# A change to a kernel

A Trainium2 kernel in raw Bass. Each change is traced through the code before it is run; then its result is given, and at the end why.

## The inputs

From the reference program:

~~~python
kernel_name = 'mk_adj_resnorm_d1_adj_r2_dda808'
_drawn_inputs = setup_inputs
def setup_inputs(seed: int=0):
    np.random.seed(seed)
    _w = jnp.asarray
    def _rec_inputs():
        import jax
        import jax.numpy as jnp
        _gk = jax.random.key(seed)
        x = -0.001003 + 1 * jax.random.normal(jax.random.fold_in(_gk, 1), (64, 128, 384), jnp.float32)
        _a = jax.random.bernoulli(jax.random.fold_in(_gk, 2), 0.0625, (64, 128, 128))
        _a = jnp.logical_or(_a, jnp.swapaxes(_a, -1, -2))
        _a = jnp.logical_or(_a, jnp.eye(128, dtype=bool))
        adj = _a.astype(jnp.int32)
        return (x, adj)
    x, adj = _rec_inputs()
    def _L0_gnn_setup():
        import jax, jax.numpy as jnp
        import numpy as np
        B, L, H = (8, 128, 384)
        R = 128
        NUM_REL = 80
        NUM_BASE = NUM_REL // 2
        key = jax.random.key(seed)
        ks = jax.random.split(key, 12)
        s = 0.02
        E = jax.random.normal(ks[3], (NUM_REL, R), jnp.float32) * s
        E = E.at[0].set(0.0)
        return {'hidden_states': jax.random.normal(ks[0], (B, L, H), jnp.float32), 'heads': jax.random.randint(ks[1], (B, L, L), 0, 2), 'rels': jax.random.randint(ks[2], (B, L, L), 0, NUM_BASE), 'E': E, 'Wadj': jax.random.normal(ks[4], (H, H), jnp.float32) * s, 'badj': jnp.zeros((H,), jnp.float32), 'Wrev': jax.random.normal(ks[5], (H, H), jnp.float32) * s, 'brev': jnp.zeros((H,), jnp.float32), 'Wself': jax.random.normal(ks[6], (H, H), jnp.float32) * s, 'bself': jnp.zeros((H,), jnp.float32), 'Wr': jax.random.normal(ks[7], (H, R), jnp.float32) * s, 'br': jnp.zeros((H,), jnp.float32), 'Wrr': jax.random.normal(ks[8], (H, R), jnp.float32) * s, 'brr': jnp.zeros((H,), jnp.float32)}
    _L0_gnn_all = _L0_gnn_setup()
    _L0_gnn_in = {k: v for k, v in _L0_gnn_all.items() if k in ('E', 'Wadj', 'badj', 'Wrev', 'brev', 'Wself', 'bself', 'Wr', 'br', 'Wrr', 'brr')}
    del _L0_gnn_all
    return {'x': x, 'adj': adj, 'L0_gnn_E': _L0_gnn_in['E'], 'L0_gnn_Wadj': _L0_gnn_in['Wadj'], 'L0_gnn_badj': _L0_gnn_in['badj'], 'L0_gnn_Wrev': _L0_gnn_in['Wrev'], 'L0_gnn_brev': _L0_gnn_in['brev'], 'L0_gnn_Wself': _L0_gnn_in['Wself'], 'L0_gnn_bself': _L0_gnn_in['bself'], 'L0_gnn_Wr': _L0_gnn_in['Wr'], 'L0_gnn_br': _L0_gnn_in['br'], 'L0_gnn_Wrr': _L0_gnn_in['Wrr'], 'L0_gnn_brr': _L0_gnn_in['brr']}
def setup_inputs(seed=0):
    import zlib
    import numpy as np
    out = dict(_drawn_inputs(seed))
    spreads = {'L0_gnn_badj': (0.0, 0.1),
     'L0_gnn_brev': (0.0, 0.1),
     'L0_gnn_bself': (0.0, 0.1),
     'L0_gnn_br': (0.0, 0.1),
     'L0_gnn_brr': (0.0, 0.1)}
    factors = {}
    for name, (base, spread) in spreads.items():
        noise = np.random.default_rng([zlib.crc32(name.encode()), seed]).standard_normal(out[name].shape)
        drawn = base * np.exp(spread * noise) if base else spread * noise
        out[name] = jnp.asarray(drawn.astype(out[name].dtype))
    for name, factor in factors.items():
        out[name] = (out[name] * factor).astype(out[name].dtype)
    return out
~~~

## The kernel

This version passes the check below. Parts that the changes do not touch are left out, as marked.

~~~python
from contextlib import ExitStack
import concourse.bass as bass
from concourse import mybir
fp32 = mybir.dt.float32
fp32r = mybir.dt.float32r
i32 = mybir.dt.int32
ALU = mybir.AluOpType
ACT = mybir.ActivationFunctionType
AX = mybir.AxisListType
B, N, H = 64, 128, 384
R = 128
NUM_REL, NUM_BASE = 80, 40
P = 128
HC = H // P
G = 4
NG = B // G
UNROLL = 2 * G
ITERS = B // UNROLL
EPS = 1e-5
# ... lines 20 to 48 stand in the diff
    with ExitStack() as ctx:
        def sb(name, shape, dt=fp32):
            return ctx.enter_context(nc.sbuf_tensor(name, shape, dt))
        def sem(name):
# ... lines 53 to 59 stand in the diff
        w_nb = sb("w_nb", [P, HC, H])
        nb_hi = sb("nb_hi", [P, HC, H], fp32r)
# ... lines 62 to 73 stand in the diff
        adj_in = [sb(f"adj_in{s}", [P, G, N], i32) for s in range(2)]
        a_r = [sb(f"a_r{s}", [P, G, N], fp32r) for s in range(2)]
        t_sum = [sb(f"t_sum{s}", [P, G, H]) for s in range(2)]
        y_out = [sb(f"y_out{s}", [P, G, H]) for s in range(2)]
        factors = [sb(f"factors{s}", [KB, G, N], fp32r) for s in range(2)]
        deg = [sb(f"deg{s}", [P, G]) for s in range(2)]
        inv_deg = [sb(f"inv_deg{s}", [P, G]) for s in range(2)]
# ... lines 81 to 87 left out
        odd_scratch = sb("odd_scratch", [P, G, N])
        x_hi = [sb(f"x_hi{s}", [P, HC * N], fp32r) for s in range(2)]
        x_lo = [sb(f"x_lo{s}", [P, HC * N], fp32r) for s in range(2)]
# ... lines 91 to 94 left out
        odd = sb("odd", [P, 2])
        odd_sum = sb("odd_sum", [P, 1])
        verdict = sb("verdict", [P, 1])
        flag = sb("flag", [1, 1], i32)
# ... lines 99 to 109 left out
        g_z = [sb(f"g_z{s}", [P, H]) for s in range(2)]
        g_t = sb("g_t", [P, H])
        g_stats = sb("g_stats", [P, 6])
        g_mv = sb("g_mv", [P, 5])
# ... lines 114 to 119 stand in the diff
        ps_z = banks[2:4]
        ps_s = banks[4:6]
        ps_c = banks[6:8]
# ... lines 123 to 138 stand in the diff
        xt_done = sem("xt_done")
        x_hi_done = sem("x_hi_done")
        x_lo_done = sem("x_lo_done")
        z_done = sem("z_done")
# ... lines 143 to 145 left out
        ctx_done = sem("ctx_done")
        resid_done = sem("resid_done")
        s_done = sem("s_done")
        t_done = sem("t_done")
        stats_done = sem("stats_done")
        y_done = sem("y_done")
        cast_done = sem("cast_done")
        at_done = sem("at_done")
        odd_done = sem("odd_done")
        odd_summed = sem("odd_summed")
        deg_row_done = sem("deg_row_done")
        factors_done = sem("factors_done")
        deg_done = sem("deg_done")
        deg_max_done = sem("deg_max_done")
        inv_deg_done = sem("inv_deg_done")
        moments_done = sem("moments_done")
        var_eps_done = sem("var_eps_done")
        root_done = sem("root_done")
# ... lines 164 to 173 stand in the diff
        g_act = sem("g_act")
        g_stored = sem("g_stored")
        class At:
            def __init__(self, it, k):
                self.it, self.k = it, k
                self.fixed = isinstance(it, int)
                self.slot, self.j, self.gslot = k % 2, k % G, (k // G) % 2
            def __add__(self, n):
# ... lines 182 to 187 stand in the diff
                return self.it * (UNROLL // G) + (self.k // G + 1 + n)
            def group_exists(self, n=0):
                return not self.fixed or 0 <= self.it * (UNROLL // G) + self.k // G + n < NG
            def transfers(self, n=0):
                return self.it * 16 + 16 * ((self.k // G + n) // 2 + 1)
        def wait(eng, s, count):
            if not isinstance(count, int) or count > 0:
                eng.wait_ge(s, count)
        def run_steps(eng, step, first, last):
            for k in range(first, UNROLL):
                step(At(0, k))
            with eng.Fori(1, ITERS - 1) as it:
                for k in range(UNROLL):
                    step(At(it, k))
            for k in range(last + 1 - UNROLL * (ITERS - 1)):
                step(At(ITERS - 1, k))
        G_COUNTED, G_COPIED, G_VAR, G_DVE = 22, 26, 37, 43
        block = ctx.enter_context(nc.Block())
# ... lines 206 to 214 stand in the diff
                s = at.gslot
                loads, stores = at.group_exists(2), at.group_exists(-1)
                to_load = at.group(1) if at.fixed else sp.snap(at.group(1))
                to_store = at.group(-2) if at.fixed else sp.snap(at.group(-2))
                if loads:
                    wait(sp, cast_done, at.group())
                    wait(sp, deg_done, at.group())
                    sp.dma_start(adj_in[s][:, :, :], dram(adj_groups, to_load)).then_inc(adj_loaded[s], 16)
                    wait(sp, resid_done, at.graphs(G - 1))
                    sp.dma_start(x_in[s][:, :, :], dram(x_groups, to_load)).then_inc(x_loaded[s], 16)
                if stores:
                    wait(sp, y_done, at.graphs(-1))
# ... lines 227 to 265 stand in the diff
                        last = nc.tensor.transpose(ps_xt[:, c * N:(c + 1) * N],
                                                   x_in[nxt.gslot][:, nxt.j, c * P:(c + 1) * P], ident)
                    last.then_inc(xt_done, 1)
                prev = at + -1
                if prev.exists():
                    wait(pe, z_hi_done, prev.graphs())
                    wait(pe, ctx_done, prev.graphs(-2))
                    a = a_r[prev.gslot][:, prev.j, :]
                    nc.tensor.matmul(ps_c[prev.slot][:, 0:H], a, z_hi[prev.slot][:, :], start=True, stop=False)
# ... lines 275 to 323 stand in the diff
                    for c in range(HC):
                        nc.tensor.transpose(banks[0][:, c * N:(c + 1) * N], gx[:, c * P:(c + 1) * P], ident)
                    nc.tensor.transpose(banks[1][:, 0:N], g_a[:, :], ident).then_inc(g_pe, 1)
                    pe.wait_ge(g_dve, b * G_DVE + G_COUNTED)
                    for s in range(2):
                        nc.tensor.transpose(banks[2 + s][0:NUM_REL + 1, 0:N], g_cnt[s][:, :], ident)
                    for s, w in enumerate((w_adj, w_rev)):
# ... lines 331 to 337 stand in the diff
                    nc.tensor.matmul(banks[6][:, 0:H], g_at[:, :], g_z[0][:, :], start=True, stop=True)
                    nc.tensor.matmul(banks[7][:, 0:H], g_a[:, :], g_z[1][:, :], start=True, stop=True)
# ... lines 340 to 366 stand in the diff
                    if done.j == 0:
                        wait(act, rstd_done, done.group())
                        wait(act, shift_done, done.group())
                        wait(act, stored[done.gslot], done.transfers(-2))
                    nc.scalar.activation(y_out[done.gslot][:, done.j, :], t_sum[done.gslot][:, done.j, :],
                                         ACT.Identity, bias=shift[done.gslot][:, done.j:done.j + 1],
                                         scale=rstd[done.gslot][:, done.j:done.j + 1]).then_inc(y_done, 1)
                if at.j == 2 and at.group_exists(-1):
                    s = 1 - at.gslot
                    wait(act, var_eps_done, at.group(-1))
                    nc.scalar.activation(root[s][:, :], var_eps[s][:, :], ACT.Sqrt).then_inc(root_done, 1)
                if at.exists():
                    wait(act, z_done, at.graphs())
                    wait(act, c_done, at.graphs(-2))
                    nc.scalar.copy(z_hi[at.slot][:, :], ps_z[at.slot][:, 0:H]).then_inc(z_hi_done, 1)
                nxt = at + 1
                if nxt.exists():
# ... lines 384 to 389 stand in the diff
                    if prev.j == 0:
                        wait(act, inv_deg_done, prev.group())
                    wait(act, resid_done, prev.graphs(-2))
                    nc.scalar.activation(ctx_sb[prev.slot][:, :], ps_c[prev.slot][:, 0:H], ACT.Copy,
                                         scale=inv_deg[prev.gslot][:, prev.j:prev.j + 1]).then_inc(ctx_done, 1)
            run_steps(act, step, -1, B - 1 + NORM_LAG)
            act.wait_ge(flag_ready, 1)
# ... lines 397 to 401 left out
        def _(pool):
            def step(at):
                cast = at.j == 0 and at.group_exists(1)
                s, nxt, prev = 1 - at.gslot, at + G, at + -1
                if cast:
                    wait(pool, adj_loaded[s], nxt.transfers())
                    wait(pool, c_done, at.graphs(-1))
                    wait(pool, odd_done, at.group(-1))
                if prev.exists():
                    wait(pool, t_done, prev.graphs(-2))
                    wait(pool, ctx_done, prev.graphs())
                    nc.gpsimd.tensor_tensor(resid[prev.slot][:, :], ctx_sb[prev.slot][:, :],
                                            x_in[prev.gslot][:, prev.j, :], ALU.add).then_inc(resid_done, 1)
                if cast:
                    nc.gpsimd.tensor_copy(a_r[s][:, :, :], adj_in[s][:, :, :]).then_inc(cast_done, 1)
            run_steps(pool, step, -4, B)
        def general(dve, b):
# ... lines 419 to 433 left out
            v(g_tmp[:, :], g_at[:, :], float(NUM_BASE), float(NUM_REL - 1), ALU.add, ALU.min)
            v(g_idx[:, 1, :], g_at[:, :], 0.0, None, ALU.is_gt)
            link(nc.vector.tensor_tensor(g_idx[:, 1, :], g_idx[:, 1, :], g_tmp[:, :], ALU.mult))
# ... lines 437 to 443 stand in the diff
                link(nc.vector.tensor_reduce(g_cnt[s][:, NUM_REL:NUM_REL + 1], a[:, :], AX.X, ALU.add))
                d = g_cnt[s][:, NUM_REL:NUM_REL + 1]
                v(g_inv[:, s:s + 1], d, 0.0, None, ALU.is_le)
# ... lines 447 to 476 left out
            v(g_ln[:, 5:6], g_ln[:, 4:5], -0.5, 1.5, ALU.mult, ALU.add)
            link(nc.vector.tensor_tensor(g_ln[:, 6:7], g_ln[:, 5:6], g_ln[:, 2:3], ALU.mult))
            v(g_y[:, :], g_t[:, :], g_mv[:, 0:1], g_ln[:, 6:7], ALU.subtract, ALU.mult)
# ... lines 480 to 505 stand in the diff
                    s = old.gslot
                    wait(dve, resid_done, old.graphs())
                    wait(dve, s_done, old.graphs())
                    wait(dve, y_done, old.graphs(-UNROLL - min(old.k, 0)))
                    nc.vector.tensor_tensor(t_sum[s][:, old.j, :], ps_s[old.slot][:, 0:H], resid[old.slot][:, :],
                                            ALU.add).then_inc(t_done, 1)
                if at.exists():
                    wait(dve, z_hi_done, at.graphs())
                    nc.vector.tensor_tensor(z_lo[at.slot][:, :], ps_z[at.slot][:, 0:H],
                                            z_hi[at.slot][:, :].bitcast(fp32), ALU.subtract).then_inc(z_lo_done, 1)
                nxt = at + 1
                if nxt.exists():
                    wait(dve, x_hi_done, nxt.graphs())
                    wait(dve, s_done, nxt.graphs(-2))
                    nc.vector.tensor_tensor(x_lo[nxt.slot][:, :], ps_xt[:, 0:HC * N],
                                            x_hi[nxt.slot][:, :].bitcast(fp32), ALU.subtract).then_inc(x_lo_done, 1)
                if old.exists():
                    wait(dve, t_done, old.graphs())
                    nc.vector.bn_stats(stats[old.gslot][:, old.j, :],
                                       t_sum[old.gslot][:, old.j, :]).then_inc(stats_done, 1)
                if at.j == 0 and at.group_exists():
                    s = at.gslot
                    wait(dve, at_done, at.group())
                    nc.vector.scalar_tensor_tensor(out=odd_scratch[:, :, :],
                                                   in0=ps_chk[:, :].rearrange("p (j n) -> p j n", j=G), scalar=0.0,
                                                   in1=a_r[s][:, :, :].bitcast(fp32), op0=ALU.is_gt,
# ... lines 532 to 537 stand in the diff
                    s = 1 - at.gslot
                    wait(dve, stats_done, at.graphs(-2))
                    m, st, steps = moments[s], stats[s], 5 * at.group(-1)
                    nc.vector.tensor_tensor(m[:, 0, :], st[:, :, 1], st[:, :, 4], ALU.add).then_inc(moments_done, 1)
                    nc.vector.tensor_tensor(m[:, 1, :], st[:, :, 1], st[:, :, 4], ALU.subtract).then_inc(moments_done, 1)
                    nc.vector.tensor_tensor(m[:, 2, :], st[:, :, 2], st[:, :, 5], ALU.add).then_inc(moments_done, 1)
                    wait(dve, moments_done, steps - 3)
                    nc.vector.tensor_tensor(m[:, 3, :], m[:, 1, :], m[:, 1, :], ALU.mult).then_inc(moments_done, 1)
                    wait(dve, moments_done, steps - 2)
                    nc.vector.tensor_scalar(m[:, 4, :], m[:, 2, :], 1.0 / H, EPS, ALU.mult, ALU.add).then_inc(moments_done, 1)
                    wait(dve, moments_done, steps)
                    nc.vector.scalar_tensor_tensor(out=var_eps[s][:, :], in0=m[:, 3, :], scalar=0.25, in1=m[:, 4, :],
                                                   op0=ALU.mult, op1=ALU.add).then_inc(var_eps_done, 1)
                if at.j == 2 and at.group_exists(-1):
                    s = 1 - at.gslot
                    w, steps = newton[s], 4 * at.group(-1)
                    wait(dve, root_done, at.group(-1))
                    nc.vector.reciprocal(w[:, 0, :], root[s][:, :]).then_inc(newton_done, 1)
                    wait(dve, newton_done, steps - 3)
# ... lines 557 to 560 left out
                    nc.vector.tensor_scalar(w[:, 3, :], w[:, 2, :], -0.5, 1.5, ALU.mult, ALU.add).then_inc(newton_done, 1)
                    wait(dve, newton_done, steps)
                    nc.vector.tensor_tensor(rstd[s][:, :], w[:, 3, :], w[:, 0, :], ALU.mult).then_inc(rstd_done, 1)
# ... lines 564 to 590 stand in the diff
           L0_gnn_Wr, L0_gnn_br, L0_gnn_Wrr, L0_gnn_brr):
    import numpy as np
# ... lines 593 to 605 stand in the diff
               for name, a in arrays.items()}
    out = nc.dram_tensor("out", (B, N, H), fp32, kind="ExternalOutput").ap()
    graph_layer(nc, out=out, **tensors)
    return run_bass_kernel_spmd(nc, [arrays], core_ids=[0]).results[0]["out"]
~~~

## The check

Each version is built for the chip and then run in the instruction-level simulator with its race detector on. The run must end, and the outputs must be finite and agree with the reference within bounds. A version can fail by a data race, a semaphore race, a deadlock, NaN or inf, wrong values, a read of memory that it has not written, or a refusal by the build. The simulator fills memory that was never written with NaN and refuses most reads of bytes that still belong to an earlier tile. The race detector takes semaphore waits and drains, with what follows from them, as order. Queue order serves between TensorE's matmuls and transposes, except in the row-tile case below; on another engine it does not order a compute instruction's write after an earlier compute instruction's read, whatever the distance. It also counts as data races, when nothing orders them, two engines on one PSUM bank and 32-partition quadrant, reads included; two matmuls from different row tiles of one tiling mode into one bank and quadrant; and two Pool instructions in which different Q7 cores both read or both write the same 16 partitions, the cores being counted from each operand's start partition. A wait on an engine's compute instruction covers its earlier compute instructions. Most reads of SBUF or PSUM bytes last written under another tensor's name are refused, padding included.

## Change 1, to the kernel above

~~~diff
--- before.py
+++ after.py
@@ -20,29 +20,25 @@
 NORM_LAG = 7
 KB = 64
 LOW = 32
-C_ID, C_IOTA = 0, P
-C_SEL_R = C_IOTA + NUM_REL
-C_SEL_RR = C_SEL_R + KB
-C_SEL_B = C_SEL_RR + KB
-C_LIM = C_SEL_B + KB
-C_ONE = C_LIM + 2
-C_END = C_ONE + P
+C_ID = 0
+C_SEL = C_ID + P
+C_LIM = C_SEL + KB
+C_END = C_LIM + 2
+R_E, R_WR, R_WRR, R_END = 0, NUM_REL, NUM_REL + H, NUM_REL + 2 * H
+B_ADJ, B_REV, B_SELF, B_R, B_RR = range(5)
 def constants():
     import numpy as np
     t = np.zeros((P, C_END), np.float32)
     t[:, C_ID:C_ID + P] = np.eye(P)
-    t[:, C_IOTA:C_IOTA + NUM_REL] = np.arange(NUM_REL)
-    t[:, C_ONE:C_ONE + P] = 1.0
     for m in (0, LOW):
-        t[[1, NUM_REL], C_SEL_R + m] = 1.0
-        t[[NUM_BASE + 1, NUM_REL], C_SEL_RR + m] = 1.0
-        t[2, C_SEL_B + m + 1] = 1.0
-        t[[0, 1], C_SEL_B + m + 2] = 1.0
+        t[[B_R, B_RR], C_SEL + m] = 1.0
+        t[B_SELF, C_SEL + m + 1] = 1.0
+        t[[B_ADJ, B_REV], C_SEL + m + 2] = 1.0
         t[m, C_LIM:C_LIM + 2] = 0.0, N
         t[m + 1, C_LIM:C_LIM + 2] = 1.0, 1.0
         t[m + 2, C_LIM:C_LIM + 2] = 0.0, 1.0
-    return t
-def graph_layer(nc, x, adj, ET, WadjT, badj, WrevT, brev, WselfT, bself, WrT, br, WrrT, brr, table, out):
+    return t, np.tile(np.arange(NUM_REL, dtype=np.float32), (P, 1))
+def graph_layer(nc, x, adj, WadjT, WrevT, WselfT, rel_weights, bias_rows, table, count_to_80, out):
     x_groups = x.rearrange("(g e) i h -> g i e h", e=G)
     adj_groups = adj.rearrange("(g e) i j -> g i e j", e=G)
     out_groups = out.rearrange("(g e) i h -> g i e h", e=G)
@@ -53,7 +49,9 @@
             return ctx.enter_context(nc.semaphore(name))
         tab = sb("tab", [P, C_END])
         ident = tab[:, C_ID:C_ID + P]
+        ones = sb("ones", [P, P])
         ones_r = sb("ones_r", [P, P], fp32r)
+        ident_r = sb("ident_r", [P, P], fp32r)
         w_adj = sb("w_adj", [P, HC, H])
         w_rev = sb("w_rev", [P, HC, H])
         w_self = sb("w_self", [P, HC, H])
@@ -62,12 +60,9 @@
         nb_lo = sb("nb_lo", [P, HC, H], fp32r)
         self_hi = sb("self_hi", [P, HC, H], fp32r)
         self_lo = sb("self_lo", [P, HC, H], fp32r)
-        e_t = sb("e_t", [R, NUM_REL])
-        wr_t = sb("wr_t", [R, H])
-        wrr_t = sb("wrr_t", [R, H])
-        ew_r = sb("ew_r", [NUM_REL + 1, H])
-        ew_rr = sb("ew_rr", [NUM_REL + 1, H])
-        biases = sb("biases", [3, H])
+        rel = sb("rel", [R, R_END])
+        e_sel = sb("e_sel", [R, 2, KB])
+        biases = sb("biases", [5, H])
         bias_all = sb("bias_all", [KB, H], fp32r)
         bias_rhs = sb("bias_rhs", [KB, H], fp32r)
         x_in = [sb(f"x_in{s}", [P, G, H]) for s in range(2)]
@@ -114,6 +109,9 @@
         g_ln = sb("g_ln", [P, 8])
         g_y = sb("g_y", [P, H])
         g_bias = sb("g_bias", [1, 3, H])
+        g_iota = sb("g_iota", [P, NUM_REL])
+        ew_r = sb("ew_r", [NUM_REL + 1, H])
+        ew_rr = sb("ew_rr", [NUM_REL + 1, H])
         banks = [ctx.enter_context(nc.psum_tensor(f"bank{i}", [P, 512], fp32)) for i in range(8)]
         ps_xt = banks[0]
         ps_chk = banks[1]
@@ -123,16 +121,19 @@
         table_in = sem("table_in")
         nb_w_in = sem("nb_w_in")
         self_w_in = sem("self_w_in")
-        rel_w_in = sem("rel_w_in")
+        rel_in = sem("rel_in")
+        first_x_loaded = sem("first_x_loaded")
         x_loaded = [sem(f"x_loaded{s}") for s in range(2)]
         adj_loaded = [sem(f"adj_loaded{s}") for s in range(2)]
         stored = [sem(f"stored{s}") for s in range(2)]
-        setup_dve = sem("setup_dve")
-        nb_split = sem("nb_split")
-        self_split = sem("self_split")
+        nb_sum_done = sem("nb_sum_done")
+        nb_hi_done = sem("nb_hi_done")
+        nb_lo_done = sem("nb_lo_done")
         self_hi_done = sem("self_hi_done")
-        ones_ready = sem("ones_ready")
-        ew_ready = sem("ew_ready")
+        self_lo_done = sem("self_lo_done")
+        consts_ready = sem("consts_ready")
+        e_sel_zero = sem("e_sel_zero")
+        e_sel_ready = sem("e_sel_ready")
         bias_summed = sem("bias_summed")
         bias_hi_done = sem("bias_hi_done")
         bias_ready = sem("bias_ready")
@@ -164,15 +165,18 @@
         newton_done = sem("newton_done")
         rstd_done = sem("rstd_done")
         shift_done = sem("shift_done")
-        verdict_steps = sem("verdict_steps")
+        odd_cleared = sem("odd_cleared")
         verdict_ready = sem("verdict_ready")
         verdict_summed = sem("verdict_summed")
         flag_ready = sem("flag_ready")
+        g_moved = sem("g_moved")
+        g_setup_pe = sem("g_setup_pe")
+        g_setup_dve = sem("g_setup_dve")
+        last_stored = sem("last_stored")
         g_loaded = sem("g_loaded")
         g_pe = sem("g_pe")
         g_dve = sem("g_dve")
         g_act = sem("g_act")
-        g_stored = sem("g_stored")
         class At:
             def __init__(self, it, k):
                 self.it, self.k = it, k
@@ -182,6 +186,8 @@
                 return At(self.it, self.k + n)
             def exists(self):
                 return not self.fixed or 0 <= UNROLL * self.it + self.k < B
+            def is_graph(self, b):
+                return self.fixed and UNROLL * self.it + self.k == b
             def graphs(self, n=0):
                 return self.it * UNROLL + (self.k + 1 + n)
             def group(self, n=0):
@@ -206,9 +212,13 @@
         @block.sync
         def _(sp):
             sp.dma_start(tab[:, :], table).then_inc(table_in, 16)
-            for g in range(2):
-                sp.dma_start(x_in[g][:, :, :], x_groups[g]).then_inc(x_loaded[g], 16)
-                sp.dma_start(adj_in[g][:, :, :], adj_groups[g]).then_inc(adj_loaded[g], 16)
+            sp.dma_start(x_in[0][:, 0:1, :], x_groups[0][:, 0:1, :]).then_inc(first_x_loaded, 16)
+            sp.dma_start(adj_in[0][:, :, :], adj_groups[0]).then_inc(adj_loaded[0], 16)
+            sp.dma_start(x_in[0][:, 1:G, :], x_groups[0][:, 1:G, :]).then_inc(x_loaded[0], 16)
+            sp.dma_start(rel[:, :], rel_weights).then_inc(rel_in, 16)
+            sp.dma_start(biases[:, :], bias_rows).then_inc(rel_in, 16)
+            sp.dma_start(adj_in[1][:, :, :], adj_groups[1]).then_inc(adj_loaded[1], 16)
+            sp.dma_start(x_in[1][:, :, :], x_groups[1]).then_inc(x_loaded[1], 16)
             def step(at):
                 if at.j:
                     return
@@ -227,39 +237,63 @@
                     sp.dma_start(dram(out_groups, to_store), y_out[1 - s][:, :, :]).then_inc(stored[1 - s], 16)
             def dram(t, i):
                 return t[i] if isinstance(i, int) else t[bass.ds(i, 1)].squeeze(0)
-            run_steps(sp, step, 0, B)
+            run_steps(sp, step, 0, B - 1)
+            for j in range(G):
+                b = B - G + j
+                sp.wait_ge(y_done, b + 1)
+                sp.dma_start(out[b], y_out[(NG - 1) % 2][:, j, :]).then_inc(last_stored, 16)
+            sp.wait_ge(flag_ready, 1)
+            general_needed = sp.value_load(flag[0:1, 0:1], min_val=0, max_val=P) > 0
             for s in range(2):
-                sp.wait_ge(stored[s], 16 * NG // 2)
-            sp.wait_ge(flag_ready, 1)
-            with sp.If(sp.value_load(flag[0:1, 0:1], min_val=0, max_val=P) > 0):
+                sp.wait_ge(stored[s], 16 * len(range(s, NG - 1, 2)))
+            sp.wait_ge(last_stored, 16 * G)
+            with sp.If(general_needed):
+                sp.dma_start(g_iota[:, :], count_to_80).then_inc(g_moved, 16)
+                for dst, row in ((ew_r[NUM_REL:NUM_REL + 1, :], B_R), (ew_rr[NUM_REL:NUM_REL + 1, :], B_RR),
+                                 (g_bias[:, 0, :], B_ADJ), (g_bias[:, 1, :], B_REV), (g_bias[:, 2, :], B_SELF)):
+                    sp.dma_start(dst, bias_rows[row:row + 1, :]).then_inc(g_moved, 16)
                 with sp.Fori(0, B) as b:
-                    sp.wait_ge(g_stored, b * 16)
+                    sp.wait_ge(g_moved, b * 16 + 16 * 6)
                     sp.dma_start(gx[:, :], x[bass.ds(b, 1)].squeeze(0)).then_inc(g_loaded, 16)
                     sp.dma_start(gadj[:, :], adj[bass.ds(b, 1)].squeeze(0)).then_inc(g_loaded, 16)
                     sp.wait_ge(g_dve, (b + 1) * G_DVE)
-                    sp.dma_start(out[bass.ds(b, 1)].squeeze(0), g_y[:, :]).then_inc(g_stored, 16)
-                sp.wait_ge(g_stored, B * 16)
+                    sp.dma_start(out[bass.ds(b, 1)].squeeze(0), g_y[:, :]).then_inc(g_moved, 16)
+                sp.wait_ge(g_moved, B * 16 + 16 * 6)
         @block.tensor
         def _(pe):
-            def products(bank, rhs_hi, rhs_lo, x_slot, more=None):
-                terms = [(x_hi, rhs_hi), (x_hi, rhs_lo), (x_lo, rhs_hi)]
+            def products(bank, slot, w_hi, w_lo, before, closed):
+                terms = [(x_hi, w_hi), (x_hi, w_lo), (x_lo, w_hi)]
                 for n, (lhs, rhs) in enumerate(terms):
-                    if lhs is x_lo and more is not None:
-                        more()
                     for c in range(HC):
-                        last = nc.tensor.matmul(bank[:, 0:H], lhs[x_slot][:, c * N:(c + 1) * N], rhs[:, c, :],
-                                                start=(n == 0 and c == 0), stop=(n == len(terms) - 1 and c == HC - 1))
+                        before(n, c)
+                        last = nc.tensor.matmul(bank[:, 0:H], lhs[slot][:, c * N:(c + 1) * N], rhs[:, c, :],
+                                                start=(n == 0 and c == 0),
+                                                stop=(closed and n == len(terms) - 1 and c == HC - 1))
                 return last
+            def degree_rows(of):
+                wait(pe, cast_done, of.group())
+                wait(pe, odd_done, of.group(-1))
+                nc.tensor.matmul(ps_chk[:, :], ones_r[:, :], a_r[of.gslot][:, :, :],
+                                 start=True, stop=True).then_inc(deg_row_done, 1)
             def step(at):
                 g = at.gslot
                 if at.exists():
                     wait(pe, x_hi_done, at.graphs())
                     wait(pe, z_lo_done, at.graphs(-2))
-                    products(ps_z[at.slot], nb_hi, nb_lo, at.slot,
-                             lambda: wait(pe, x_lo_done, at.graphs())).then_inc(z_done, 1)
+                    def before(term, c):
+                        if at.is_graph(0) and term == 0:
+                            wait(pe, nb_hi_done, c + 1)
+                        if at.is_graph(0) and term == 1:
+                            wait(pe, nb_lo_done, c + 1)
+                        if term == 2 and c == 0:
+                            wait(pe, x_lo_done, at.graphs())
+                    products(ps_z[at.slot], at.slot, nb_hi, nb_lo, before, True).then_inc(z_done, 1)
                 nxt = at + 1
                 if nxt.exists():
-                    if nxt.j == 0:
+                    if nxt.is_graph(0):
+                        wait(pe, table_in, 16)
+                        wait(pe, first_x_loaded, 16)
+                    elif nxt.j == 0 or nxt.is_graph(1):
                         wait(pe, x_loaded[nxt.gslot], nxt.transfers())
                     wait(pe, x_lo_done, nxt.graphs(-1))
                     for c in range(HC):
@@ -275,49 +309,50 @@
                     wait(pe, z_lo_done, prev.graphs())
                     nc.tensor.matmul(ps_c[prev.slot][:, 0:H], a, z_lo[prev.slot][:, :],
                                      start=False, stop=True).then_inc(c_done, 1)
-                if at.j == 0 and at.group_exists():
-                    wait(pe, factors_done, at.group())
-                    for j in range(G):
-                        last = nc.tensor.transpose(ps_chk[:, j * N:(j + 1) * N], a_r[g][:, j, :].bitcast(fp32), ident)
-                    last.then_inc(at_done, 1)
-                if at.j == 2 and at.group_exists(1):
-                    wait(pe, cast_done, at.group(1))
-                    wait(pe, odd_done, at.group())
-                    nc.tensor.matmul(ps_chk[:, :], ones_r[:, :], a_r[1 - g][:, :, :],
-                                     start=True, stop=True).then_inc(deg_row_done, 1)
+                if at.j == 2 and at.group_exists(1) and not at.is_graph(-2):
+                    degree_rows(at + G)
                 if at.exists():
                     wait(pe, t_done, at.graphs(-2))
+                    if at.is_graph(1):
+                        wait(pe, bias_ready, 2)
+                    def before(term, c):
+                        if at.is_graph(0) and term == 0:
+                            wait(pe, self_hi_done, c + 1)
+                        if at.is_graph(0) and term == 1:
+                            wait(pe, self_lo_done, c + 1)
+                    bank = ps_s[at.slot]
+                    products(bank, at.slot, self_hi, self_lo, before, False)
+                    if at.is_graph(0):
+                        pe.wait_ge(e_sel_ready, 2)
+                        pe.wait_ge(rel_in, 32)
+                        bias_bank = ps_s[1][0:KB, 0:H]
+                        nc.tensor.matmul(bias_bank, e_sel[:, 0, :], rel[:, R_WR:R_WR + H], start=True, stop=False)
+                        nc.tensor.matmul(bias_bank, e_sel[:, 1, :], rel[:, R_WRR:R_WRR + H], start=False, stop=False)
+                        nc.tensor.matmul(bias_bank, tab[0:5, C_SEL:C_SEL + KB], biases[:, :],
+                                         start=False, stop=True).then_inc(bias_summed, 1)
+                        degree_rows(at)
+                    if at.is_graph(0):
+                        wait(pe, bias_ready, 2)
                     if at.j == 0:
                         wait(pe, factors_done, at.group())
-                    bank = ps_s[at.slot]
-                    nc.tensor.matmul(bank[:, 0:H], factors[g][:, at.j, :], bias_rhs[:, :], start=True, stop=False)
-                    for n, (lhs, rhs) in enumerate([(x_hi, self_hi), (x_hi, self_lo), (x_lo, self_hi)]):
-                        for c in range(HC):
-                            last = nc.tensor.matmul(bank[:, 0:H], lhs[at.slot][:, c * N:(c + 1) * N], rhs[:, c, :],
-                                                    start=False, stop=(n == 2 and c == HC - 1))
-                    last.then_inc(s_done, 1)
-            pe.wait_ge(rel_w_in, 16 * 10)
-            nc.tensor.matmul(ps_z[0][0:NUM_REL, 0:H], e_t[:, :], wr_t[:, :], start=True, stop=True)
-            nc.tensor.matmul(ps_z[1][0:NUM_REL, 0:H], e_t[:, :], wrr_t[:, :],
-                             start=True, stop=True).then_inc(setup_dve, 1)
-            pe.wait_ge(ew_ready, 2)
-            pe.wait_ge(table_in, 16)
-            nc.tensor.matmul(ps_s[0][0:KB, 0:H], tab[0:NUM_REL + 1, C_SEL_R:C_SEL_R + KB], ew_r[:, :],
-                             start=True, stop=False)
-            nc.tensor.matmul(ps_s[0][0:KB, 0:H], tab[0:NUM_REL + 1, C_SEL_RR:C_SEL_RR + KB], ew_rr[:, :],
-                             start=False, stop=False)
-            nc.tensor.matmul(ps_s[0][0:KB, 0:H], tab[0:3, C_SEL_B:C_SEL_B + KB], biases[:, :],
-                             start=False, stop=True).then_inc(bias_summed, 1)
-            pe.wait_ge(ones_ready, 1)
-            pe.wait_ge(bias_ready, 2)
-            pe.wait_ge(nb_split, 2)
-            pe.wait_ge(self_split, 1)
+                    nc.tensor.matmul(bank[:, 0:H], factors[g][:, at.j, :], bias_rhs[:, :],
+                                     start=False, stop=True).then_inc(s_done, 1)
+                if at.j == 0 and at.group_exists():
+                    for j in range(G):
+                        last = nc.tensor.matmul(ps_chk[:, j * N:(j + 1) * N], a_r[g][:, j, :], ident_r[:, :],
+                                                start=True, stop=True)
+                    last.then_inc(at_done, 1)
+            pe.wait_ge(consts_ready, 2)
             run_steps(pe, step, -2, B)
             pe.wait_ge(verdict_ready, 1)
-            nc.tensor.matmul(ps_chk[0:1, 0:1], verdict[:, 0:1], tab[:, C_ONE:C_ONE + 1],
+            nc.tensor.matmul(ps_chk[0:1, 0:1], verdict[:, 0:1], ones[:, 0:1],
                              start=True, stop=True).then_inc(verdict_summed, 1)
             pe.wait_ge(flag_ready, 1)
             with pe.If(pe.value_load(flag[0:1, 0:1], min_val=0, max_val=P) > 0):
+                for s, w in enumerate((R_WR, R_WRR)):
+                    nc.tensor.matmul(banks[2 + s][0:NUM_REL, 0:H], rel[:, R_E:R_E + NUM_REL], rel[:, w:w + H],
+                                     start=True, stop=True).then_inc(g_setup_pe, 1)
+                pe.wait_ge(g_setup_dve, 2)
                 with pe.Fori(0, B) as b:
                     pe.wait_ge(g_loaded, (b + 1) * 32)
                     pe.wait_ge(g_dve, b * G_DVE + 1)
@@ -331,7 +366,7 @@
                         for c in range(HC):
                             nc.tensor.matmul(banks[4 + s][:, 0:H], g_xt[:, c * N:(c + 1) * N], w[:, c, :],
                                              start=(c == 0), stop=False)
-                        last = nc.tensor.matmul(banks[4 + s][:, 0:H], tab[0:1, C_ONE:C_ONE + P], g_bias[:, s, :],
+                        last = nc.tensor.matmul(banks[4 + s][:, 0:H], ones[0:1, :], g_bias[:, s, :],
                                                 start=False, stop=True)
                     last.then_inc(g_pe, 1)
                     pe.wait_ge(g_dve, b * G_DVE + G_COPIED)
@@ -340,27 +375,24 @@
                     for c in range(HC):
                         nc.tensor.matmul(banks[0][:, 0:H], g_xt[:, c * N:(c + 1) * N], w_self[:, c, :],
                                          start=(c == 0), stop=False)
-                    nc.tensor.matmul(banks[0][:, 0:H], tab[0:1, C_ONE:C_ONE + P], g_bias[:, 2, :],
+                    nc.tensor.matmul(banks[0][:, 0:H], ones[0:1, :], g_bias[:, 2, :],
                                      start=False, stop=False)
                     nc.tensor.matmul(banks[0][:, 0:H], g_cnt_t[0][:, :], ew_r[:, :], start=False, stop=False)
                     nc.tensor.matmul(banks[0][:, 0:H], g_cnt_t[1][:, :], ew_rr[:, :],
                                      start=False, stop=True).then_inc(g_pe, 1)
         @block.scalar
         def _(act):
-            act.dma_start(w_adj[:, :, :], WadjT.rearrange("(c p) o -> p c o", p=P)).then_inc(nb_w_in, 16)
-            act.dma_start(w_rev[:, :, :], WrevT.rearrange("(c p) o -> p c o", p=P)).then_inc(nb_w_in, 16)
-            for dst, src in ((e_t[:, :], ET), (wr_t[:, :], WrT), (wrr_t[:, :], WrrT),
-                             (ew_r[NUM_REL:NUM_REL + 1, :], br), (ew_rr[NUM_REL:NUM_REL + 1, :], brr),
-                             (biases[0:1, :], badj), (biases[1:2, :], brev), (biases[2:3, :], bself)):
-                act.dma_start(dst, src).then_inc(rel_w_in, 16)
-            for s, src in enumerate((badj, brev)):
-                act.dma_start(g_bias[:, s, :], src).then_inc(rel_w_in, 16)
-            act.dma_start(g_bias[:, 2, :], bself).then_inc(self_w_in, 16)
-            act.dma_start(w_self[:, :, :], WselfT.rearrange("(c p) o -> p c o", p=P)).then_inc(self_w_in, 16)
-            act.wait_ge(bias_summed, 1)
-            nc.scalar.copy(bias_all[:, :], ps_s[0][0:KB, 0:H]).then_inc(bias_hi_done, 1)
-            act.wait_ge(self_w_in, 32)
-            nc.scalar.copy(self_hi[:, :, :], w_self[:, :, :]).then_inc(self_hi_done, 1)
+            by_chunk = "(c p) o -> p c o"
+            act.dma_start(w_adj[:, :, :], WadjT.rearrange(by_chunk, p=P)).then_inc(nb_w_in, 16)
+            act.dma_start(w_rev[:, :, :], WrevT.rearrange(by_chunk, p=P)).then_inc(nb_w_in, 16)
+            act.dma_start(w_self[:, :, :], WselfT.rearrange(by_chunk, p=P)).then_inc(self_w_in, 16)
+            def high_parts():
+                for c in range(HC):
+                    act.wait_ge(nb_sum_done, c + 1)
+                    nc.scalar.copy(nb_hi[:, c, :], w_nb[:, c, :]).then_inc(nb_hi_done, 1)
+                act.wait_ge(self_w_in, 16)
+                for c in range(HC):
+                    nc.scalar.copy(self_hi[:, c, :], w_self[:, c, :]).then_inc(self_hi_done, 1)
             def step(at):
                 done = at + -NORM_LAG
                 if done.exists():
@@ -384,6 +416,11 @@
                     wait(act, xt_done, nxt.graphs())
                     wait(act, s_done, nxt.graphs(-2))
                     nc.scalar.copy(x_hi[nxt.slot][:, :], ps_xt[:, 0:HC * N]).then_inc(x_hi_done, 1)
+                if at.is_graph(-1):
+                    high_parts()
+                if at.is_graph(0):
+                    act.wait_ge(bias_summed, 1)
+                    nc.scalar.copy(bias_all[:, :], ps_s[1][0:KB, 0:H]).then_inc(bias_hi_done, 1)
                 prev = at + -1
                 if prev.exists():
                     wait(act, c_done, prev.graphs())
@@ -437,7 +474,7 @@
             for s, a in enumerate((g_a, g_at)):
                 def over_c(t):
                     return t.unsqueeze(1).to_broadcast([P, NUM_REL, N])
-                iota = tab[:, C_IOTA:C_IOTA + NUM_REL].unsqueeze(2).to_broadcast([P, NUM_REL, N])
+                iota = g_iota[:, :].unsqueeze(2).to_broadcast([P, NUM_REL, N])
                 link(nc.vector.tensor_tensor(g_hot[:, :, :], over_c(g_idx[:, s, :]), iota, ALU.is_equal))
                 link(nc.vector.tensor_tensor(g_hot[:, :, :], g_hot[:, :, :], over_c(a[:, :]), ALU.mult))
                 link(nc.vector.tensor_reduce(g_cnt[s][:, 0:NUM_REL], g_hot[:, :, :], AX.X, ALU.add))
@@ -480,26 +517,50 @@
             assert n[0] == G_DVE
         @block.vector
         def _(dve):
-            nc.vector.memset(odd_sum[:, :], 0.0).then_inc(verdict_steps, 1)
+            nc.vector.memset(odd_sum[:, :], 0.0).then_inc(odd_cleared, 1)
+            nc.vector.memset(ones[:, :], 1.0).then_inc(odd_cleared, 1)
+            nc.vector.memset(e_sel[:, :, :], 0.0).then_inc(e_sel_zero, 1)
+            dve.wait_ge(odd_cleared, 2)
+            nc.vector.tensor_copy(ones_r[:, :], ones[:, :]).then_inc(consts_ready, 1)
             dve.wait_ge(table_in, 16)
-            nc.vector.tensor_copy(ones_r[:, :], tab[:, C_ONE:C_ONE + P]).then_inc(ones_ready, 1)
-            dve.wait_ge(nb_w_in, 32)
-            nc.vector.tensor_tensor(w_nb[:, :, :], w_adj[:, :, :], w_rev[:, :, :], ALU.add).then_inc(verdict_steps, 1)
-            dve.wait_ge(verdict_steps, 2)
-            nc.vector.tensor_copy(nb_hi[:, :, :], w_nb[:, :, :]).then_inc(nb_split, 1)
-            dve.wait_ge(nb_split, 1)
-            nc.vector.tensor_tensor(nb_lo[:, :, :], w_nb[:, :, :], nb_hi[:, :, :].bitcast(fp32),
-                                    ALU.subtract).then_inc(nb_split, 1)
-            dve.wait_ge(setup_dve, 1)
-            nc.vector.tensor_copy(ew_r[0:NUM_REL, :], ps_z[0][0:NUM_REL, 0:H]).then_inc(ew_ready, 1)
-            nc.vector.tensor_copy(ew_rr[0:NUM_REL, :], ps_z[1][0:NUM_REL, 0:H]).then_inc(ew_ready, 1)
-            dve.wait_ge(bias_hi_done, 1)
-            nc.vector.tensor_copy(bias_rhs[0:LOW, :], bias_all[0:LOW, :].bitcast(fp32)).then_inc(bias_ready, 1)
-            nc.vector.tensor_tensor(bias_rhs[LOW:KB, :], ps_s[0][LOW:KB, 0:H], bias_all[LOW:KB, :].bitcast(fp32),
-                                    ALU.subtract).then_inc(bias_ready, 1)
-            dve.wait_ge(self_hi_done, 1)
-            nc.vector.tensor_tensor(self_lo[:, :, :], w_self[:, :, :], self_hi[:, :, :].bitcast(fp32),
-                                    ALU.subtract).then_inc(self_split, 1)
+            nc.vector.tensor_copy(ident_r[:, :], ident).then_inc(consts_ready, 1)
+            def weights():
+                dve.wait_ge(nb_w_in, 32)
+                for c in range(HC):
+                    nc.vector.tensor_tensor(w_nb[:, c, :], w_adj[:, c, :], w_rev[:, c, :],
+                                            ALU.add).then_inc(nb_sum_done, 1)
+                for c in range(HC):
+                    dve.wait_ge(nb_hi_done, c + 1)
+                    nc.vector.tensor_tensor(nb_lo[:, c, :], w_nb[:, c, :], nb_hi[:, c, :].bitcast(fp32),
+                                            ALU.subtract).then_inc(nb_lo_done, 1)
+                for c in range(HC):
+                    dve.wait_ge(self_hi_done, c + 1)
+                    nc.vector.tensor_tensor(self_lo[:, c, :], w_self[:, c, :], self_hi[:, c, :].bitcast(fp32),
+                                            ALU.subtract).then_inc(self_lo_done, 1)
+            def bias_side():
+                dve.wait_ge(rel_in, 32)
+                dve.wait_ge(e_sel_zero, 1)
+                for s, row in enumerate((1, NUM_BASE + 1)):
+                    nc.vector.tensor_copy(e_sel[:, s, 0:LOW + 1:LOW],
+                                          rel[:, R_E + row:R_E + row + 1].to_broadcast([R, 2])).then_inc(e_sel_ready, 1)
+                dve.wait_ge(bias_hi_done, 1)
+                nc.vector.tensor_copy(bias_rhs[0:LOW, :], bias_all[0:LOW, :].bitcast(fp32)).then_inc(bias_ready, 1)
+                nc.vector.tensor_tensor(bias_rhs[LOW:KB, :], ps_s[1][LOW:KB, 0:H], bias_all[LOW:KB, :].bitcast(fp32),
+                                        ALU.subtract).then_inc(bias_ready, 1)
+            def degrees(of):
+                s = of.gslot
+                wait(dve, adj_loaded[s], of.transfers())
+                nc.vector.tensor_reduce(deg[s][:, :], adj_in[s][:, :, :], AX.X, ALU.add).then_inc(deg_done, 1)
+                wait(dve, deg_row_done, of.group())
+                wait(dve, s_done, of.graphs(-1 - G - of.j))
+                nc.vector.tensor_scalar(factors[s][:, :, :], ps_chk[0:KB, :].rearrange("p (j n) -> p j n", j=G),
+                                        tab[0:KB, C_LIM:C_LIM + 1], tab[0:KB, C_LIM + 1:C_LIM + 2],
+                                        ALU.max, ALU.min).then_inc(factors_done, 1)
+                wait(dve, deg_done, of.group())
+                nc.vector.tensor_scalar(deg[s][:, :], deg[s][:, :], 1.0, None, ALU.max).then_inc(deg_max_done, 1)
+                wait(dve, deg_max_done, of.group())
+                wait(dve, ctx_done, of.graphs(-1 - G - of.j))
+                nc.vector.reciprocal(inv_deg[s][:, :], deg[s][:, :]).then_inc(inv_deg_done, 1)
             def step(at):
                 old = at + -2
                 if old.exists():
@@ -523,17 +584,6 @@
                     wait(dve, t_done, old.graphs())
                     nc.vector.bn_stats(stats[old.gslot][:, old.j, :],
                                        t_sum[old.gslot][:, old.j, :]).then_inc(stats_done, 1)
-                if at.j == 0 and at.group_exists():
-                    s = at.gslot
-                    wait(dve, at_done, at.group())
-                    nc.vector.scalar_tensor_tensor(out=odd_scratch[:, :, :],
-                                                   in0=ps_chk[:, :].rearrange("p (j n) -> p j n", j=G), scalar=0.0,
-                                                   in1=a_r[s][:, :, :].bitcast(fp32), op0=ALU.is_gt,
-                                                   op1=ALU.not_equal, accum_out=odd[:, s:s + 1]).then_inc(odd_done, 1)
-                    wait(dve, odd_done, at.group())
-                    wait(dve, odd_summed, at.group(-1))
-                    nc.vector.tensor_tensor(odd_sum[:, :], odd_sum[:, :], odd[:, s:s + 1],
-                                            ALU.add).then_inc(odd_summed, 1)
                 if at.j == 1 and at.group_exists(-1):
                     s = 1 - at.gslot
                     wait(dve, stats_done, at.graphs(-2))
@@ -548,6 +598,18 @@
                     wait(dve, moments_done, steps)
                     nc.vector.scalar_tensor_tensor(out=var_eps[s][:, :], in0=m[:, 3, :], scalar=0.25, in1=m[:, 4, :],
                                                    op0=ALU.mult, op1=ALU.add).then_inc(var_eps_done, 1)
+                if at.j == 1 and at.group_exists():
+                    s = at.gslot
+                    wait(dve, at_done, at.group())
+                    nc.vector.scalar_tensor_tensor(out=odd_scratch[:, :, :],
+                                                   in0=ps_chk[:, :].rearrange("p (j n) -> p j n", j=G), scalar=0.0,
+                                                   in1=a_r[s][:, :, :].bitcast(fp32), op0=ALU.is_gt,
+                                                   op1=ALU.not_equal, accum_out=odd[:, s:s + 1]).then_inc(odd_done, 1)
+                    wait(dve, odd_done, at.group())
+                    wait(dve, odd_summed, at.group(-1))
+                    wait(dve, odd_cleared, 2)
+                    nc.vector.tensor_tensor(odd_sum[:, :], odd_sum[:, :], odd[:, s:s + 1],
+                                            ALU.add).then_inc(odd_summed, 1)
                 if at.j == 2 and at.group_exists(-1):
                     s = 1 - at.gslot
                     w, steps = newton[s], 4 * at.group(-1)
@@ -564,27 +626,25 @@
                     wait(dve, rstd_done, at.group(-1))
                     nc.vector.scalar_tensor_tensor(out=shift[s][:, :], in0=moments[s][:, 0, :], scalar=-0.5,
                                                    in1=rstd[s][:, :], op0=ALU.mult, op1=ALU.mult).then_inc(shift_done, 1)
-                if at.j == 3 and at.group_exists(1):
-                    s = 1 - at.gslot
-                    wait(dve, adj_loaded[s], (at + G).transfers())
-                    nc.vector.tensor_reduce(deg[s][:, :], adj_in[s][:, :, :], AX.X, ALU.add).then_inc(deg_done, 1)
-                    wait(dve, deg_row_done, at.group(1))
-                    wait(dve, s_done, at.graphs(-G))
-                    nc.vector.tensor_scalar(factors[s][:, :, :], ps_chk[0:KB, :].rearrange("p (j n) -> p j n", j=G),
-                                            tab[0:KB, C_LIM:C_LIM + 1], tab[0:KB, C_LIM + 1:C_LIM + 2],
-                                            ALU.max, ALU.min).then_inc(factors_done, 1)
-                    wait(dve, deg_done, at.group(1))
-                    nc.vector.tensor_scalar(deg[s][:, :], deg[s][:, :], 1.0, None, ALU.max).then_inc(deg_max_done, 1)
-                    wait(dve, deg_max_done, at.group(1))
-                    wait(dve, ctx_done, at.graphs(-G))
-                    nc.vector.reciprocal(inv_deg[s][:, :], deg[s][:, :]).then_inc(inv_deg_done, 1)
+                if at.is_graph(-1):
+                    weights()
+                if at.is_graph(0):
+                    bias_side()
+                    degrees(at)
+                if at.j == 3 and at.group_exists(1) and not at.is_graph(-1):
+                    degrees(at + 1)
+                if at.is_graph(B - G + 1):
+                    dve.wait_ge(odd_summed, NG)
+                    nc.vector.tensor_scalar(verdict[:, :], odd_sum[:, :], 0.0, None, ALU.is_gt).then_inc(verdict_ready, 1)
             run_steps(dve, step, -2, B + 2)
-            dve.wait_ge(odd_summed, NG)
-            nc.vector.tensor_scalar(verdict[:, :], odd_sum[:, :], 0.0, None, ALU.is_gt).then_inc(verdict_ready, 1)
             dve.wait_ge(verdict_summed, 1)
             nc.vector.tensor_copy(flag[:, :], ps_chk[0:1, 0:1]).then_inc(flag_ready, 1)
             dve.wait_ge(flag_ready, 1)
             with dve.If(dve.value_load(flag[0:1, 0:1], min_val=0, max_val=P) > 0):
+                for s, t in enumerate((ew_r, ew_rr)):
+                    dve.wait_ge(g_setup_pe, s + 1)
+                    nc.vector.tensor_copy(t[0:NUM_REL, :], banks[2 + s][0:NUM_REL, 0:H]).then_inc(g_setup_dve, 1)
+                dve.wait_ge(g_moved, 16 * 6)
                 with dve.Fori(0, B) as b:
                     general(dve, b)
 def kernel(x, adj, L0_gnn_E, L0_gnn_Wadj, L0_gnn_badj, L0_gnn_Wrev, L0_gnn_brev, L0_gnn_Wself, L0_gnn_bself,
@@ -593,13 +653,12 @@
     import concourse.bacc as bacc
     from concourse.bass_utils import run_bass_kernel_spmd
     arrays = {"x": x, "adj": adj}
-    for name, a in (("E", L0_gnn_E), ("Wadj", L0_gnn_Wadj), ("Wrev", L0_gnn_Wrev), ("Wself", L0_gnn_Wself),
-                    ("Wr", L0_gnn_Wr), ("Wrr", L0_gnn_Wrr)):
-        arrays[name + "T"] = np.asarray(a).T
-    for name, a in (("badj", L0_gnn_badj), ("brev", L0_gnn_brev), ("bself", L0_gnn_bself),
-                    ("br", L0_gnn_br), ("brr", L0_gnn_brr)):
-        arrays[name] = np.asarray(a).reshape(1, H)
-    arrays["table"] = constants()
+    for name, a in (("WadjT", L0_gnn_Wadj), ("WrevT", L0_gnn_Wrev), ("WselfT", L0_gnn_Wself)):
+        arrays[name] = np.asarray(a).T
+    arrays["rel_weights"] = np.concatenate([np.asarray(a).T for a in (L0_gnn_E, L0_gnn_Wr, L0_gnn_Wrr)], axis=1)
+    arrays["bias_rows"] = np.stack([np.asarray(a) for a in (L0_gnn_badj, L0_gnn_brev, L0_gnn_bself,
+                                                            L0_gnn_br, L0_gnn_brr)])
+    arrays["table"], arrays["count_to_80"] = constants()
     nc = bacc.Bacc("TRN2", target_bir_lowering=False, num_devices=1)
     arrays = {name: np.ascontiguousarray(a) for name, a in arrays.items()}
     tensors = {name: nc.dram_tensor(name, a.shape, mybir.dt.from_np(a.dtype), kind="ExternalInput").ap()
~~~

### Trace

1. Hunks in order.
- Constants: `tab` shrinks to ident, one 64-column selector `C_SEL` and limits; the 0..79 row becomes input `count_to_80`.
- Tensors: adds `ones`, `ident_r`, `rel` [128,848], `e_sel` [128,2,64], five-row `biases`, `g_iota`; moves `ew_r`/`ew_rr`.
- Semaphores: per-chunk weight semaphores, `first_x_loaded`, `rel_in`, `last_stored`, `g_moved`, `g_setup_*`, `odd_cleared`; adds `is_graph`.
- SP: splits the first x load and stores the last group per graph.
- PE: chunked weight waits, bias sum in `ps_s[1]`, degree rows of group 0 at graph 0, bias product last, `ident_r` matmuls for the transposed adjacency.
- ACT: `high_parts` at graph -1, bias copy at graph 0.
- DVE: `weights`, `bias_side`, `degrees`; the odd check moves to j==1, the verdict to graph 61.
- Host: stacked arrays.

2. Selector algebra. Column m (0 or 32) gets E[1]·Wr from `e_sel[:, 0, :]`, E[41]·Wrr from `e_sel[:, 1, :]`, and br+brr from rows `B_R, B_RR`. Column m+1 gets bself and m+2 gets badj+brev. The old table picked `ew_r[1]`+br, `ew_rr[41]`+brr, bself, badj+brev. These are the same sums. `0:LOW + 1:LOW` names columns 0 and 32, two elements, matching `to_broadcast([R, 2])`. `rel` is 80+384+384 = 848 = `R_END`. Unselected columns are zero through `memset(e_sel)`, waited on by `e_sel_zero`.

3. Space. Per partition, `tab` loses 336 floats (1344 B). `ones`, `ident_r` and `e_sel` add 512 B each and `g_iota` 320 B; `rel` equals the three tensors it replaces (320+1536+1536 = 3392). Net +512 B. The total cannot be formed from the printed lines, and the growth is small.

4. Start-up, PE. `pe.wait_ge(consts_ready, 2)` needs only DVE memsets and `table_in`. Step -2 is excluded by `not at.is_graph(-2)`. Step -1 waits `table_in` and `first_x_loaded`, then transposes graph 0: `xt_done`=1. Step 0 waits `x_hi_done` 1, chunks of `nb_hi` and `nb_lo`, then `x_lo_done` 1, giving `z_done`=1; it transposes graph 1 after `x_loaded[0]` 16. Then come the self products, `e_sel_ready` 2, `rel_in` 32, the bias sum, degree rows, `bias_ready` 2, `factors_done` 1, `s_done`=1, `at_done`=1.

5. Can ACT or DVE be stuck behind PE here? ACT step -1 copies `x_hi`, then `high_parts` needs only `nb_sum_done` and DMAs. DVE step -1 writes `x_lo[0]`, then `weights` needs only ACT. ACT step 0 needs `z_done` 1 and `xt_done` 2, both before PE's `e_sel_ready` wait. DVE step 0 writes `z_lo` and `x_lo[1]`, then `e_sel`, releasing PE. PE sums, ACT copies, DVE gives `bias_ready` 2. DVE `degrees` then waits `deg_row_done` 1, whose PE wait is `cast_done` 1. Pool makes that at k=-4 after `adj_loaded[0]` 16 with its other counts non-positive. No cycle.

6. Weight split ordering. `nb_lo` reads `w_nb` written by DVE itself; the wait `nb_hi_done, c + 1` follows ACT's `nb_sum_done, c + 1`, so the write is ordered. `self_lo` reads `w_self` with no direct DMA wait, but `self_hi_done` follows ACT's `self_w_in` 16. PE's terms 0 and 1 wait every chunk before its first read; term 2 reuses `nb_hi`. Closed.

7. Bank 5 holds the bias sum and then graph 1. ACT reads it after `bias_summed`, DVE after `bias_hi_done`, and PE waits `bias_ready` 2 before graph 1. Could the detour spoil bank 4's open group? The PSUM page of the Trainium skill says `first_mm` clears only the bank holding the output. Bias and degree matmuls start in banks 5 and 1, so bank 4 keeps its bits and the closing `start=False` product adds. Graph 1's start then clears bank 5 with M=128, all four quadrants. The K=5 bias matmul and the K=128 ones all begin at row 0, so no two distinct row tiles meet.

8. `ps_chk` life. Group 0: degree rows, DVE `factors`, PE `factors_done` 1, four matmuls, `at_done` 1, DVE odd check at step 1, `odd_done` 1. Group 1: PE step 2 calls `degree_rows(at + G)`, waiting `cast_done` 2 and `odd_done` 1. Does DVE reach the odd check without PE step 2? Its step 1 needs `z_hi_done` 2, `x_hi_done` 3 (PE's step-1 transposes) and `s_done` 1; all precede. DVE step 3 consumes the degree rows, and PE step 4 waits `factors_done` 2 before overwriting. Later groups repeat this.

9. The new matmul gives `a_r`ᵀ·I; entries are 0 or 1, exact in fp32r. Both operands are fp32r tensors written by Pool and DVE copies. Each of the four starts clears bits, not data, so earlier columns survive.

10. `degrees(at + 1)` at k=7: k becomes 8, slot 0, `group()`=3, `transfers()`=32, and `graphs(-5)`=4 for `s_done` and `ctx_done`. Old counts at k=7: `at.graphs(-G)` = 4. For group 0 the count is -4, skipped. In the last pass k=3 serves group 15 and k=7 is refused by `group_exists(1)`. The rewrite of `deg[s]` two groups later has `t_done` waits between, each on a DVE instruction after the old reciprocal.

11. Cast reuse of `a_r[0]` at pool k=4 waits `c_done` 4 and `odd_done` 1. Degree rows and transposes precede `at_done`, which precedes the odd check, so all readers are covered. The rewrite of `odd[:, s]` at group g+2 follows group g+1's `odd_summed` wait, which covers group g's sum. The memset of `odd_sum` is covered by `odd_cleared` 2.

12. x and adjacency loads. Graph 0 rests on `first_x_loaded`, graphs 1..3 on `x_loaded[0]` 16 through `nxt.is_graph(1)`. Pool's residual reads follow `ctx_done`, itself after those PE waits. The reload of slot 0 waits `cast_done` 1, `deg_done` 1 and `resid_done` 4. `rel_in` carries two DMAs but every wait asks the full 32.

13. Final stores. SP now ends at k=7; its last j==0 step is k=4, storing group 14. Totals: slot 0 has 8 stores (128), slot 1 has 7 (112), matching `len(range(s, NG - 1, 2))`. ACT for group 15 waits `stored[1]` at 112+0 = 112, reachable. The loop stores graphs 60..63 from `y_out[1]` after `y_done` 61..64; `last_stored` 64 is awaited.

14. Verdict at graph 61 (k=5, j==1) comes after group 15's odd sum, so `odd_summed` 16 is met. PE writes `ps_chk[0:1, 0:1]` after `verdict_ready`. The adjacency is symmetric with ones on the diagonal, so flag is 0 and the general branch is skipped. In that branch SP awaits `g_moved` 96 before `g_loaded`, so PE's `g_bias` and `ew_r` reads are ordered; no `link` is added, so `G_DVE` holds. Its unprinted body does not decide here.

15. Host names match the new signature one for one, and the arrays are made contiguous before declaration.

16. No fault was found. The riskiest new access is the bias sum borrowing `ps_s[1]` while bank 4's group is open; `wait(pe, bias_ready, 2)` and the per-bank clearing close it. The new waits at graph 0 form no cycle. The forecast is a pass.

Verdict before the run: it passes the check (chance of passing: 88 in 100).

### Result

The version passed the check.

## Why change 1 passed

A near version deadlocked:

~~~text
DeadlockException: Deadlock detected!
simulate(): machine quiescent with 10 timeline(s) still parked — deadlock:
  Core 0: DVE waits for PE, PE waits for DVE.
  The program has branches, so an instruction said to be still to come may never run.
  Core 0: DVE is stuck at I-1652 (TensorScalarPtr, kernel.py:591): at_done (Sem136) is 0 and must be >= 1. PE I-252 (Matmult, kernel.py:343) would add 1, but comes 10 instructions after I-240, where PE is stuck; 5 more instructions would add to it.
[cut]
~~~

From that version to this one (the hunks that bear on the fault; 4 others are left out):

~~~diff
--- before.py
+++ after.py
@@ -586,16 +585,4 @@
                     nc.vector.bn_stats(stats[old.gslot][:, old.j, :],
                                        t_sum[old.gslot][:, old.j, :]).then_inc(stats_done, 1)
-                if at.j == 0 and at.group_exists():
-                    s = at.gslot
-                    wait(dve, at_done, at.group())
-                    nc.vector.scalar_tensor_tensor(out=odd_scratch[:, :, :],
-                                                   in0=ps_chk[:, :].rearrange("p (j n) -> p j n", j=G), scalar=0.0,
-                                                   in1=a_r[s][:, :, :].bitcast(fp32), op0=ALU.is_gt,
-                                                   op1=ALU.not_equal, accum_out=odd[:, s:s + 1]).then_inc(odd_done, 1)
-                    wait(dve, odd_done, at.group())
-                    wait(dve, odd_summed, at.group(-1))
-                    wait(dve, odd_cleared, 2)
-                    nc.vector.tensor_tensor(odd_sum[:, :], odd_sum[:, :], odd[:, s:s + 1],
-                                            ALU.add).then_inc(odd_summed, 1)
                 if at.j == 1 and at.group_exists(-1):
                     s = 1 - at.gslot
@@ -612,4 +599,16 @@
                     nc.vector.scalar_tensor_tensor(out=var_eps[s][:, :], in0=m[:, 3, :], scalar=0.25, in1=m[:, 4, :],
                                                    op0=ALU.mult, op1=ALU.add).then_inc(var_eps_done, 1)
+                if at.j == 1 and at.group_exists():
+                    s = at.gslot
+                    wait(dve, at_done, at.group())
+                    nc.vector.scalar_tensor_tensor(out=odd_scratch[:, :, :],
+                                                   in0=ps_chk[:, :].rearrange("p (j n) -> p j n", j=G), scalar=0.0,
+                                                   in1=a_r[s][:, :, :].bitcast(fp32), op0=ALU.is_gt,
+                                                   op1=ALU.not_equal, accum_out=odd[:, s:s + 1]).then_inc(odd_done, 1)
+                    wait(dve, odd_done, at.group())
+                    wait(dve, odd_summed, at.group(-1))
+                    wait(dve, odd_cleared, 2)
+                    nc.vector.tensor_tensor(odd_sum[:, :], odd_sum[:, :], odd[:, s:s + 1],
+                                            ALU.add).then_inc(odd_summed, 1)
                 if at.j == 2 and at.group_exists(-1):
                     s = 1 - at.gslot
~~~

The easiest place to break was graph 0. PE now does the start-up bias sum inside `step`, waiting for `e_sel_ready` 2, then `bias_ready` 2 and `factors_done` 1. Only after those does it issue the four matmuls that give `at_done`. DVE supplies all three counts from `bias_side()` and `degrees(at)` at the end of its own step 0.

The odd check waits for `at_done`, so it must follow those calls in DVE's stream. Here its guard is `if at.j == 1 and at.group_exists():`, which places it in step 1.

In the near version the guard was `at.j == 0`, so the check preceded `bias_side()` in step 0. Its message shows DVE stuck at I-1652 with `at_done` 0, needing 1, and PE stuck at I-240, before I-252. The message does not print PE's wait; `e_sel_ready` is likely, since it is the first of PE's waits there that only the later DVE code can meet. The four other differing hunks are not printed here; the listing sets them apart as not bearing on the fault.

The original kernel kept the check at `at.j == 0` safely: its bias setup ran before `run_steps`, and `factors` for the next group were made at `at.j == 3`. The rule comes from the code and the message: an engine held at a wait never issues the later instruction its partner needs.

On a chip. No chip run of this version is shown, and a pass in the simulator leaves that open.

The trace in hindsight. The forecast was right. Steps 5 and 8 decide it together: step 5 shows DVE reaching `bias_side()` and `degrees` in step 0 without needing `at_done`, and step 8 puts the odd check "at step 1", with `z_hi_done` 2, `x_hi_done` 3 and `s_done` 1 all reachable. The final step ranks the shared bank 5 as the riskiest access, while the near run shows the place of the odd check was the narrower margin. Step 14 leaves the general branch's body, partly left out, unsettled; with a symmetric adjacency the flag is 0, so this pass does not exercise it. The pass settles the start-up order and the final store counts for the simulator.

To carry over. When one-time setup moves into the pipelined steps of several engines, write out each engine's first step in program order and check that every wait comes after the instructions that its producer needs from the same engine.
